# A change to a kernel

A Trainium2 kernel in raw Bass. Each change is traced through the code before it is run; then its result is given, and at the end why.

## The kernel

This version passes the check below. Parts that the changes do not touch are left out, as marked.

~~~python
from contextlib import ExitStack
import numpy as np
import concourse.bass as bass
from concourse import mybir
ALU = mybir.AluOpType
ACT = mybir.ActivationFunctionType
F32 = mybir.dt.float32
AX_X = mybir.AxisListType.X
P = 128
EPS = 1e-5
GROUP = 4
ONE = 1
TWO = 2
LAST_STAGE = 7
def wide(ap, axis, n):
    shape = list(ap.shape)
    shape[axis] = n
    return ap.broadcast_to(shape)
class Parts:
    pass
class Chain:
    def __init__(self, eng, sem, before=0, length=None):
        self.eng, self.sem, self.before, self.length, self.n = eng, sem, before, length, 0
# ... lines 24 to 27 left out
    def close(self):
        assert self.length == self.n, (self.length, self.n)
def decoder(nc, d, out):
    B, T, D = d["x"].shape
    NG = B // GROUP
    GT = GROUP * T
    KD = D // P
    NKV = d["ctx_768"].shape[1]
    DC = d["ctx_768"].shape[2]
    KB = 125
    NJ = NKV // KB
    C1 = DC - P
    XH, XD = 16, D // 16
    XU = 4
    SU = XH // XU
    HALF = P // 2
    AH, AD = 8, 64
    E = 8
    SLOTS = 2 * P
    HALVES = (2 * B * T - E) // P + E
    PAIRED = HALVES // 2
    NT = PAIRED + E // 2
    ctx = ExitStack()
    with ctx:
        def sb(name, shape, dt=F32):
            return ctx.enter_context(nc.sbuf_tensor(name, shape, dt))
        stage_sems = []
        def sem(name):
            stage_sems.append(nc.alloc_semaphore(name=name))
            return stage_sems[-1]
        counts = []
        def count(name, start=ONE):
            counts.append((sem(name), start))
            return counts[-1][0]
# ... lines 62 to 70 left out
        psum = ctx.enter_context(nc.psum_tensor("banks", [P, 8, 512], F32))
        bank = [psum[:, i, :] for i in range(8)]
# ... lines 73 to 108 left out
        early = ctx.enter_context(ExitStack())
        def first_stage(name, shape):
            return early.enter_context(nc.sbuf_tensor(name, shape, F32))
# ... lines 112 to 121 left out
        XP = 4
        x_loaded = [sem(f"x_loaded{i}") for i in range(XP)]
# ... lines 124 to 184 left out
        with nc.Block() as block:
            @block.sync
            def _(sp):
                per = B // XP
                for i in range(XP):
                    sp.dma_start(x[:, i * per:(i + 1) * per, :],
                                 d["x"][i * per:(i + 1) * per].rearrange("b t d -> t b d")).then_inc(x_loaded[i], 16)
                for dst, src in setup_loads:
                    sp.dma_start(dst, src, allow_slow_non_contiguous=True).then_inc(loads, 16)
                for dst, src in later_loads:
                    sp.dma_start(dst, src, allow_slow_non_contiguous=True).then_inc(later, 16)
            @block.gpsimd
            def _(pool):
                made = Chain(pool, const_ready)
                made(pool.memset(ident[:], 0.0))
                made(pool.affine_select(out=ident[:], in_=ident[:], compare_op=ALU.not_equal, fill=1.0,
                                        base=0, pattern=[[-1, P]], channel_multiplier=1))
                for n in range(2):
                    wt = xa[n]
                    made(pool.memset(wt.wk[C1:P, 1, :], 0.0))
                    made(pool.memset(wt.wv[C1:P, 1, :], 0.0))
            @block.vector
            def _(dve):
                for b in range(B):
                    if b % (B // XP) == 0:
                        dve.wait_ge(x_loaded[b // (B // XP)], 16)
                    residual_stats(dve, b)
                dve.wait_ge(fold_ps, 1)
                dve.tensor_tensor(w.bo[:], w.bo[:], bank[0][0:T, 0:D], ALU.add)
                dve.tensor_tensor(xa[0].post[:], xa[0].post[:], bank[3][0:T, 0:D], ALU.add)
            @block.tensor
            def _(pe):
                pe.wait_ge(loads, 16 * len(setup_loads))
                for k in range(4):
                    pe.matmul(bank[0][0:T, 0:D], wide(w.bv[:, k:k + 1], 1, T), w.o[:, k, :],
                              start=(k == 0), stop=(k == 3))
                for k in range(KD):
                    last = pe.matmul(bank[3][0:T, 0:D], wide(xa[0].bv[:, k:k + 1], 1, T), xa[0].wo[:, k, :],
                                     start=(k == 0), stop=(k == KD - 1))
                last.then_inc(fold_ps, 1)
# ... lines 225 to 277 left out
        def rows_by_head(act, by_head, ps, rows_ready):
            for n in range(2):
                turned = ps[0:1, n * D:(n + 1) * D].rearrange("o (p h d) -> o h d p", h=2, d=XD)
# ... lines 281 to 309 left out
        def make_rstd_dve(dve, chain, std_ready, std_asked, stats, rs, tmp, double, six=None, width=D):
# ... lines 311 to 314 left out
            dve.sem_inc(std_asked, 1)
# ... lines 316 to 324 left out
        env = Parts()
        env.nc, env.d, env.B, env.T, env.D, env.NG, env.GT, env.KD = (
            nc, d, B, T, D, NG, GT, KD)
        env.NKV, env.DC, env.KB, env.NJ, env.C1, env.XH, env.XD, env.AH = (
            NKV, DC, KB, NJ, C1, XH, XD, AH)
        env.AD, env.E, env.bank, env.x, env.mv, env.rstd, env.ident, env.norm_tmp = (
            AD, E, bank, x, mv, rstd, ident, norm_tmp)
        env.stat6, env.scratch, env.w, env.xa, env.sem, env.count, env.start_counts = (
            stat6, scratch, w, xa, sem, count, start_counts)
        env.psum, env.XU, env.SU, env.HALF = psum, XU, SU, HALF
        env.residual_stats, env.make_rstd_dve, env.make_rstd_act = (
            residual_stats, make_rstd_dve, make_rstd_act)
# ... lines 337 to 351 stand in the diff
        for stage in stages[:LAST_STAGE]:
            stage(env)
# ... lines 354 to 365 stand in the diff
    UNITS = GROUP * 2
    HU = H // 2
    SCORE = (bank[0], bank[1])
    TURNED, PV, OT, Y = bank[2], bank[3], bank[6], bank[7]
# ... lines 370 to 375 left out
    with ExitStack() as st:
        def sb(name, shape):
            return st.enter_context(nc.sbuf_tensor(name, shape, F32))
# ... lines 379 to 383 left out
        xn = sb("sa_xn", [T, GROUP, D])
# ... lines 385 to 395 left out
        count, flag = e.count, sem
        std_asked, std_ready = flag("sa_std_asked"), flag("sa_std_ready")
        pre = flag("sa_pre")
        xn_ready = count("sa_xn_ready")
        xT_ps = count("sa_xT_ps")
        xT_ready = count("sa_xT_ready")
# ... lines 402 to 425 left out
        with nc.Block() as block:
            @block.sync
            def _(sp):
                for b in range(B):
                    sp.wait_ge(c_read, ONE + least(b - CROWS + 1))
                    rows_of = e.d["ctx_768"][b].rearrange("(j p) c -> p j c", p=e.KB)
                    for at in (slice(0, R16), slice(R16, e.KB)):
                        sp.dma_start(crows[at, b % CROWS], rows_of[at]).then_inc(c_loaded[b % CROWS], 16)
            @block.tensor
            def _(pe):
                def job(g, r, j, n):
                    to = JOB[n % 2]
                    if j == "xT":
                        pe.wait_ge(xn_ready, ONE + g * GROUP + GROUP)
# ... lines 440 to 444 left out
                    if j in ("q", "k"):
                        wt, done, ready, to = (w.q, q_ps, q_ready, JOB[0]) if j == "q" else \
                                              (w.k, k_ps, k_ready, JOB[1])
                        if n == 0:
                            pe.wait_ge(xT_ready, ONE + g * KD + KD)
# ... lines 450 to 667 left out
        HALF = 2.0 ** -0.5
# ... lines 669 to 674 left out
            def _(pool):
                e.fold_wide(pool, wide_ready)
            @block.tensor
            def _(pe):
                e.fold_pe(pe, wide_ready)
                e.bias_rows(pe, 0, bank[2], rows_ps)
                pe.wait_ge(rows_ready, 4)
                e.bias_cols(pe, rows, bank[3], cols_ps)
# ... lines 683 to 724 left out
def context_writer(e, layer, first, n, tag, sb):
    nc, sem, bank, ident, d = e.nc, e.sem, e.bank, e.ident, e.d
    H, HD, KB, NJ, NKV, DC, C1, VH = e.XH, e.XD, e.KB, e.NJ, e.NKV, e.DC, e.C1, e.VH
    D = e.D
# ... lines 729 to 737 left out
    halves = sb(tag + "halves", [P, 2, 2, 2, NKV + 1], F32R)
# ... lines 739 to 772 left out
    def sync(sp):
        sp.wait_ge(preset, PRESETS)
        for i in range(min(n, LOADS)):
            load(sp, i)
        done = LOADS
        for i in range(n):
            if layer == 1:
                while done < min(n, i + 2 + LOADS):
                    load(sp, done)
                    done += 1
            store(sp, i)
            if layer == 0 and i + LOADS < n:
                load(sp, i + LOADS)
    def stored(sp):
        for r in range(2):
            sp.wait_ge(k_stored[r], 16 * ((n + 1 - r) // 2))
            sp.wait_ge(v_stored[r], 16 * ((n + 1 - r) // 2))
# ... lines 790 to 797 left out
    def project(pe, i):
# ... lines 799 to 808 left out
        for js, to, done, ready in ((range(2), V01[i % 2], v01_ps, v01_ready),
                                    (range(2, NJ), V2[i % 2], v2_ps, v2_ready)):
            pe.wait_ge(ready, ONE + least(i - 1))
            for j in js:
                at = j % 2 * D
# ... lines 814 to 817 left out
    def tensor(pe, i):
        if layer == 1:
            if i == 0:
                turn(pe, 0)
            if i + 1 < n:
                turn(pe, i + 1)
        project(pe, i)
    def all_read(pe):
        pe.wait_ge(k_low, ONE + 2 * n)
        pe.wait_ge(v01_ready, ONE + n)
        pe.wait_ge(v2_ready, ONE + n)
# ... lines 829 to 852 left out
    def presets(dve):
        dve.memset(v[:], 0.0).then_inc(preset, 1)
        dve.wait_ge(preset, 1)
        dve.memset(v[:, :, :, :, HD:VH], 1.0).then_inc(preset, 1)
        for r in range(2):
            dve.tensor_scalar(halves[:, r, :, :, NKV], ident[:, 0:4].rearrange("p (m l) -> p m l", l=2),
                              0.0, None, ALU.mult).then_inc(preset, 1)
        if layer == 0:
            dve.memset(ctxT[C1:P, :, 1, :], 0.0).then_inc(preset, 1)
        else:
            dve.memset(cnat[:, :, :, DC:CW], 0.0).then_inc(preset, 1)
    def norm(dve, i):
        r = i % LOADS
        dve.wait_ge(ctx_loaded[r], 32 * (i // LOADS) + 32)
        for j in range(NJ):
            row = (first + i) * NJ + j
# ... lines 869 to 887 left out
    c.sync, c.stored, c.tensor, c.all_read = sync, stored, tensor, all_read
    c.scalar, c.presets, c.vector = scalar, presets, vector
    return c
def project_context(e):
    nc, sem, bank = e.nc, e.sem, e.bank
    B = e.B
    with ExitStack() as st:
        def sb(name, shape, dt=F32):
            return st.enter_context(nc.sbuf_tensor(name, shape, dt))
# ... lines 897 to 905 left out
            def _(sp):
                c.sync(sp)
                c.stored(sp)
            @block.tensor
            def _(pe):
                for i in range(B):
                    c.tensor(pe, i)
                    if i == HEADS:
                        pe.wait_ge(fold_chain, e.FOLDS)
                        e.bias_rows(pe, 1, bank[0], rows_ps)
                    if i == COLS:
                        pe.wait_ge(rows_ready, 4)
                        e.bias_cols(pe, rows, bank[1], cols_ps)
            @block.scalar
            def _(act):
                for i in range(B):
                    c.scalar(act, i)
                    if i == ASK:
                        e.make_rstd_act(act, c_std, c_asked, ctmp)
                    if i == HEADS:
                        act.wait_ge(fold_chain, e.FOLDS)
                        e.weights_by_head(act, 1)
                        act.wait_ge(rows_ps, 1)
                        e.rows_by_head(act, rows, bank[0], rows_ready)
                    if i == COLS:
                        act.wait_ge(cols_ps, 1)
                        e.bias_by_head(act, 1, bank[1])
            @block.vector
            def _(dve):
                c.presets(dve)
                for i in range(B):
                    c.vector(dve, i)
                    if i == ASK:
                        chain = Chain(dve, c_chain)
                        e.make_rstd_dve(dve, chain, c_std, c_asked, e.cmv, e.crstd[:], ctmp, False, e.cstat, e.DC)
                        e.fold_dve(dve, fold_chain)
def cross_attention(e, layer):
    nc, sem, psum, bank, x, mv, rstd, ident, d = e.nc, e.sem, e.psum, e.bank, e.x, e.mv, e.rstd, e.ident, e.d
    T, D, B, NG, KD, H, HD = e.T, e.D, e.B, e.NG, e.KD, e.XH, e.XD
    KB, NJ, NKV = e.KB, e.NJ, e.NKV
    HU, SU, HALF = e.XU, e.SU, e.HALF
# ... lines 947 to 951 left out
    SS = SU * NJ
    VW, VH = P // HU, e.VH
# ... lines 954 to 957 left out
    RING = 4
# ... lines 959 to 961 left out
    with ExitStack() as st:
        def sb(name, shape, dt=F32):
            return st.enter_context(nc.sbuf_tensor(n_ + name, shape, dt))
        def count(name):
            return e.count(n_ + name)
        def flag(name):
            return sem(n_ + name)
        xn = sb("xn", [T, D])
# ... lines 970 to 985 left out
        zeroed, made = flag("zeroed"), flag("made")
# ... lines 987 to 989 left out
        xn_ready, xT_ps, xT_ready = count("xn_ready"), count("xT_ps"), count("xT_ready")
# ... lines 991 to 1004 left out
        with nc.Block() as block:
            @block.sync
            def _(sp):
                def load_keys(g, s, half):
# ... lines 1009 to 1013 left out
                    for h in range(2):
                        for again in range(2):
                            at = h * HALF + again * 2 * HD
# ... lines 1017 to 1030 left out
                def load_query(g, s):
# ... lines 1032 to 1034 left out
                    for h in range(2):
                        for l in range(2):
                            for again in range(2):
                                at = h * HALF + (2 * l + again) * HD
# ... lines 1039 to 1060 left out
            def _(pe):
# ... lines 1062 to 1111 left out
                def values(g, u):
# ... lines 1113 to 1117 left out
                    for c in range(NJ):
                        for j in range(HU):
                            at = (c * H + q * HU + j) * VH
# ... lines 1121 to 1145 left out
                def group(g, is_first, last):
                    for i in range(NU * NJ):
                        u, c = divmod(i, NJ)
                        s, at = divmod(i, SS)
# ... lines 1150 to 1180 left out
            def _(act):
                e.make_rstd_act(act, std_ready, std_asked, e.norm_tmp)
                def copy_xT(g, s):
# ... lines 1184 to 1186 left out
                    act.activation(xnT[:].rearrange("p k t -> p (k t)"), JOB[:, 0:KD * T],
                                   ACT.Copy).then_inc(xT_ready, 1)
# ... lines 1189 to 1204 left out
                def group(g, is_first, last):
                    for i in range(NU * NJ):
                        u, c = divmod(i, NJ)
                        s, at = divmod(i, SS)
# ... lines 1209 to 1225 left out
            def _(pool):
                def make_diag(g, u):
                    pool.wait_ge(max_done, ONE + g * (2 * NU) + 2 * (u + 1))
                    pool.wait_ge(st_ps, ONE + since(g, NU * NJ, NJ * (u - RING + 1)))
                    pool.tensor_tensor(diag[:, u % RING], wide(ident[0:T, 0:T].unsqueeze(1), 1, HU),
                                      wide(mx[:, u % RING, :].unsqueeze(2), 2, T), ALU.mult).then_inc(diag_ready, 1)
                def add_post(g, s):
                    b = g * GROUP + s
                    pool.wait_ge(xn_ready, ONE + b + 1)
# ... lines 1235 to 1256 left out
            def _(dve):
                dve.memset(v[:, :, VROW:], 0.0).then_inc(made, 1)
                chain = Chain(dve, pre)
                e.make_rstd_dve(dve, chain, std_ready, std_asked, mv, rstd[:], e.norm_tmp, layer == 1, e.stat6)
                dve.tensor_scalar(ones[:], ident[0:T, 0:KB], 0.0, 1.0, ALU.mult, ALU.add).then_inc(made, 1)
                def norm_x(g, s):
                    b = g * GROUP + s
                    dve.wait_ge(xT_ps, ONE + b)
                    dve.tensor_scalar(xn[:], x[:, b, :], mv[:, b, 0:1], rstd[:, bass.ds(b, 1)],
                                      ALU.subtract, ALU.mult).then_inc(xn_ready, 1)
                def split_q(g, s):
# ... lines 1268 to 1270 left out
                    dve.tensor_tensor(q_all[:], JOB[:, 0:KD * T].rearrange("p (m t) -> p m t", t=T),
                                      wide(a.bq[:].unsqueeze(2), 2, T), ALU.add).then_inc(q_ready, 1)
# ... lines 1273 to 1305 left out
                def group(g, is_first, last):
                    for i in range(NU * NJ):
                        u, c = divmod(i, NJ)
                        s, at = divmod(i, SS)
# ... lines 1310 to 1333 left out
def experts(e, layer):
    nc, sem, bank, x, mv, rstd, ident, d = e.nc, e.sem, e.bank, e.x, e.mv, e.rstd, e.ident, e.d
    T, D, B, NG, GT, KD, E = e.T, e.D, e.B, e.NG, e.GT, e.KD, e.E
    n_ = f"f{layer}_"
    w1_d, w2_d = d[f"L{layer}_ffn_w1"], d[f"L{layer}_ffn_w2"]
    FF = w1_d.shape[2]
    NF = FF // P
    BIG = 3.0e38
    SLOTS = e.SLOTS
# ... lines 1343 to 1349 stand in the diff
        def count(name, start=ONE):
# ... lines 1351 to 1358 stand in the diff
        xn_ready, xT_ps, xT_ready = count("xn_ready"), count("xT_ps"), count("xT_ready")
# ... lines 1360 to 1369 stand in the diff
            logit = tmp("logit", [T, B, E])
            iota_i = tmp("iota_i", [T, NI], mybir.dt.int32)
            iota = tmp("iota", [T, NI])
            before = tmp("before", [T, T])
            ones = tmp("ones", [T, T])
            t0, one1, one2 = tmp("t0", [T, B, E]), tmp("one1", [T, B, E]), tmp("one2", [T, B, E])
            both = tmp("both", [T, B, E])
            num = tmp("num", [T, B, E])
            run = tmp("run", [T, 2, B, E])
            top = tmp("top", [T, 6, B])
            steps = tmp("steps", [T, E, STEPS])
            tiles = tmp("tiles", [T, 2, E])
            tend = tmp("tend", [T, 2, 2, E])
            jump = tmp("jump", [T, E])
# ... lines 1384 to 1390 stand in the diff
            with nc.Block() as block:
                @block.sync
                def _(sp):
                    gate = d["L0_ffn_gate_w"] if layer == 0 else d["router_T"]
                    with nc.allow_non_contiguous_dma(reason="eight columns of the gate"):
# ... lines 1396 to 1411 stand in the diff
                    made(pool.iota(iota_i[:], pattern=[[1, NI]], base=0, channel_multiplier=0))
                    made(pool.memset(ones[:], 1.0))
# ... lines 1414 to 1421 stand in the diff
                    def turn_in(g):
                        pe.wait_ge(xn_ready, ONE + g * GROUP + GROUP)
                        if g >= 2:
                            pe.wait_ge(xT_ready, ONE + (g - 1) * KD)
# ... lines 1426 to 1430 left out
                    def gate(g):
                        pe.wait_ge(xT_ready, ONE + (g + 1) * KD)
# ... lines 1433 to 1441 left out
                    for g in range(NG):
                        if g + 1 < NG:
                            turn_in(g + 1)
                        gate(g)
                    pe.wait_ge(chosen, 1)
                    pe.wait_ge(const_made, 4)
# ... lines 1448 to 1453 stand in the diff
                    for g in range(NG):
                        for k in range(KD):
                            act.wait_ge(xT_ps, ONE + g * KD + k + 1)
                            if g >= 2:
                                act.wait_ge(logit_ps, ONE + g - 1)
                            act.activation(xTg[:, g % 2, k, :], bank[g % 2 * KD + k][:, 0:GT], ACT.Copy)\
                               .then_inc(xT_ready, 1)
                    act.wait_ge(exp_asked, 1)
                    act.activation(top[:, 2, :], top[:, 2, :], ACT.Exp).then_inc(exp_done, 1)
                @block.vector
                def _(dve):
# ... lines 1465 to 1467 left out
                    def normed(g):
                        for s in range(GROUP):
                            b = g * GROUP + s
                            dve.tensor_scalar(xn[:, b, :], x[:, b, :], mv[:, b, 0:1], rstd[:, b:b + 1],
                                              ALU.subtract, ALU.mult).then_inc(xn_ready, 1)
# ... lines 1473 to 1481 left out
                    normed(0)
                    normed(1)
                    for g in range(NG):
                        if g + 2 < NG:
# ... lines 1486 to 1494 stand in the diff
                    def first_of_max(values, value, index, onehot):
                        link(dve.tensor_reduce(top[:, value, :], values, AX_X, ALU.max))
                        link(dve.tensor_tensor(t0[:], values, over_experts(value), ALU.is_equal))
                        link(dve.tensor_scalar(t0[:], t0[:], -float(E), float(E), ALU.mult, ALU.add))
                        link(dve.tensor_tensor(t0[:], t0[:], iw, ALU.add))
                        link(dve.tensor_reduce(top[:, index, :], t0[:], AX_X, ALU.min))
                        link(dve.tensor_tensor(onehot[:], iw, over_experts(index), ALU.is_equal))
# ... lines 1502 to 1506 left out
                    dve.sem_inc(chosen, 1)
                    link(dve.tensor_tensor(top[:, 2, :], top[:, 3, :], top[:, 0, :], ALU.subtract))
                    dve.sem_inc(exp_asked, 1)
# ... lines 1510 to 1516 left out
                    at, step = 0, 1
                    while step < B:
# ... lines 1519 to 1521 left out
                        at, step = 1 - at, 2 * step
# ... lines 1523 to 1556 left out
                    link(dve.tensor_tensor(num[:], run[:, at], num[:], ALU.subtract))
                    nf = num[:].rearrange("t b n -> t (b n)")
                    link(dve.tensor_tensor(nf, nf, bank[6][0:T, 0:B * E], ALU.add))
                    link(dve.tensor_tensor(far[:], num[:], wide(pairs.unsqueeze(1), 1, B), ALU.is_ge))
                    link(dve.tensor_tensor(far[:], far[:], wide(jump[:].unsqueeze(1), 1, B), ALU.mult))
                    link(dve.tensor_tensor(num[:], num[:], wide(single.unsqueeze(1), 1, B), ALU.add))
                    link(dve.tensor_tensor(num[:], num[:], far[:], ALU.add))
# ... lines 1564 to 1570 stand in the diff
        x_slots = tile_sb("x_slots", [P, 2, NS, D])
        xT = tile_sb("xT", [P, 2, KD, SLOTS])
        w1 = tile_sb("w1", [P, 2, KD, FF])
        w2 = tile_sb("w2", [P, 2, NF, D])
        b1 = tile_sb("b1", [P, 2, NF])
# ... lines 1576 to 1594 stand in the diff
                for r in range(2):
                    tile(i * 2 + r, i, r)
            for n in range((PAIRED - 1) // 2 * 2, NT):
# ... lines 1598 to 1625 stand in the diff
                    sp.wait_ge(y_ready, TWO + n - 1)
                    expert = sp.value_load(owner[0:1, bass.ds(n, 1)], min_val=0, max_val=E - 1)
                    one = bass.ds(expert, 1)
                    sp.dma_start(w1[:, r], w1_d[one].rearrange("o (k p) f -> p (o k) f", p=P))\
                      .then_inc(w_loaded[r], 16)
                    sp.dma_start(w2[:, r], w2_d[one].rearrange("o (k p) n -> p (o k) n", p=P))\
                      .then_inc(w_loaded[r], 16)
                    if layer == 0:
# ... lines 1634 to 1661 stand in the diff
                            at = (k * NS + j) * P
                            last = pe.transpose(bank[0][:, at:at + P], x_slots[:, r, j, k * P:(k + 1) * P],
                                                ident[:])
                    last.then_inc(turned, 1)
                def tile(n, i, r):
                    width = halves(n) * P
# ... lines 1668 to 1675 left out
                    if after(n, i, r):
                        turn(*after(n, i, r))
                    pe.wait_ge(y_ready, TWO + n - 1)
                    for j in range(halves(n)):
                        for f in range(NF):
                            if j == 0:
                                pe.wait_ge(h_raw if layer == 0 else h_ready, ONE + n * NF + f + 1)
# ... lines 1683 to 1692 stand in the diff
            def _(act):
                def copy_xT(n, i, r):
                    act.wait_ge(turned, TWO + n + 1)
                    width = halves(n) * P
                    act.activation(xT[:, r, :, 0:width],
                                   bank[0][:, 0:KD * SLOTS].rearrange("p (k s) -> p k s", s=SLOTS)[:, :, 0:width],
                                   ACT.Copy).then_inc(xT_copied, 1)
                def tile(n, i, r):
                    width = halves(n) * P
                    for f in range(NF):
                        act.wait_ge(up_ps, ONE + n * NF + f + 1)
                        act.wait_ge(down_ps, ONE + n)
                        if layer == 0:
                            act.activation(hT[:, f, 0:width], bank[1 + f % 3][:, 0:width], ACT.Gelu,
                                           bias=b1[:, r, f:f + 1]).then_inc(h_raw, 1)
                        else:
# ... lines 1709 to 1717 stand in the diff
            def _(dve):
                def tile(n, i, r):
                    width = halves(n) * P
                    if layer == 1:
                        for f in range(NF):
# ... lines 1723 to 1726 left out
                    dve.wait_ge(y_free, TWO + n - 1)
                    for j in range(halves(n)):
                        ps = bank[4 + 2 * r + j][:, 0:D]
                        if layer == 0:
                            last = dve.tensor_tensor(y[:, r, j, :], ps, b2[:, r, :], ALU.add)
# ... lines 1732 to 1750 stand in the diff
                @block.sync
                def _(sp):
                    late.sync(sp)
# ... lines 1754 to 1793 stand in the diff
    EE = 512
    NE = EE // P
    with ExitStack() as st:
        def sb(name, shape):
            return st.enter_context(nc.sbuf_tensor("ga_" + name, shape, F32))
        def count(name):
            return e.count("ga_" + name)
        def flag(name):
            return sem("ga_" + name)
        rstd1 = sb("rstd1", [T, B])
        xn = sb("xn", [T, GROUP, D])
# ... lines 1805 to 1813 left out
        xn_ready, xT_ps, xT_ready = count("xn_ready"), count("xT_ps"), count("xT_ready")
# ... lines 1815 to 1824 left out
        with nc.Block() as block:
            @block.tensor
            def _(pe):
                def turn_in(g):
                    pe.wait_ge(xn_ready, ONE + g * GROUP + GROUP)
# ... lines 1830 to 1840 left out
                def base(g):
                    pe.wait_ge(xT_ready, ONE + g * KD + KD)
# ... lines 1843 to 1855 left out
                def scores(g):
                    pe.wait_ge(qk_ready, ONE + g * 2 + 2)
                    for s in range(GROUP):
                        at = slice(s * T, (s + 1) * T)
                        last = pe.matmul(bank[3][0:T, at], kT[:, at], qT[:, at], start=True, stop=True)
                    last.then_inc(a_ps, 1)
                def attend(g):
                    pe.wait_ge(a_ready, ONE + g + 1)
                    pe.wait_ge(v_ready, ONE + g * GROUP + GROUP)
                    for m in range(NE):
                        if m >= 2:
                            pe.wait_ge(u_ready, ONE + g * NE + m + 1)
                        for s in range(GROUP):
                            at = slice(s * T, (s + 1) * T)
# ... lines 1870 to 1913 left out
            def _(act):
                e.make_rstd_act(act, std1, asked1, e.norm_tmp)
                e.make_rstd_act(act, std2, asked2, e.norm_tmp)
                def copy_xT(g):
                    for k in range(KD):
# ... lines 1919 to 1921 left out
                        act.activation(xnT[:, g % 2, k, :], bank[k][:, 0:GT], ACT.Copy).then_inc(xT_ready, 1)
                def silu_z(g):
                    act.wait_ge(z_ps, ONE + g + 1)
                    act.wait_ge(qk_ready, ONE + g * 2)
                    act.activation(zT[:], bank[2][:, 0:GT], ACT.Silu, bias=w.b_in_u[:, 8:9]).then_inc(z_ready, 1)
# ... lines 1927 to 1934 left out
                def relu(g):
                    act.wait_ge(a_ps, ONE + g + 1)
                    act.wait_ge(av_ps, ONE + g * NE)
                    act.activation(aT[:], bank[3][0:T, 0:GT], ACT.Relu, scale=1.0 / T).then_inc(a_relu, 1)
# ... lines 1939 to 1958 left out
            def _(pool):
                for g in range(NG):
                    pool.wait_ge(xn1_ready, ONE + g * GROUP + GROUP)
                    pool.tensor_tensor(xn1[:], xn1[:], wide(w.b_out[:].unsqueeze(1), 1, GROUP), ALU.add)\
                        .then_inc(xn1_based, 1)
# ... lines 1964 to 2055 left out
~~~

## The check

Each version is built for the chip and then run in the instruction-level simulator with its race detector on. The run must end, and the outputs must be finite and agree with the reference within bounds. A version can fail by a data race, a semaphore race, a deadlock, NaN or inf, wrong values, a read of memory that it has not written, or a refusal by the build. The simulator fills memory that was never written with NaN and refuses most reads of bytes that still belong to an earlier tile. The race detector takes semaphore waits and drains, with what follows from them, as order. Queue order serves between TensorE's matmuls and transposes, except in the row-tile case below; on another engine it does not order a compute instruction's write after an earlier compute instruction's read, whatever the distance. It also counts as data races, when nothing orders them, two engines on one PSUM bank and 32-partition quadrant, reads included; two matmuls from different row tiles of one tiling mode into one bank and quadrant; and two Pool instructions in which different Q7 cores both read or both write the same 16 partitions, the cores being counted from each operand's start partition. A wait on an engine's compute instruction covers its earlier compute instructions. Most reads of SBUF or PSUM bytes last written under another tensor's name are refused, padding included.

## Change 1, to the kernel above

~~~diff
--- before.py
+++ after.py
@@ -337,15 +337,16 @@
         env.k_halves = nc.dram_tensor("k_halves", [B, 2, 2, P, NKV + 1], F32, kind="Internal").ap()
         env.v_rows = nc.dram_tensor("v_rows", [B, P, NJ * XH * (XD + 1)], F32, kind="Internal").ap()
         env.q_halves = nc.dram_tensor("q_halves", [2, 2, 2, P, T], F32, kind="Internal").ap()
-        slot_x = nc.dram_tensor("slot_x", [(NT + PAIRED) * P, D], F32, kind="Internal").ap()
-        slot_y = nc.dram_tensor("slot_y", [(NT + PAIRED) * P, D], F32, kind="Internal").ap()
+        env.x_rows = nc.dram_tensor("x_rows", [ONE + B * T, D], F32, kind="Internal").ap()
+        env.y_rows = nc.dram_tensor("y_rows", [ONE + 2 * B * T + (NT + PAIRED) * P, D], F32, kind="Internal").ap()
+        env.out = out
         env.cstat = cstat
         env.cmv, env.crstd, env.VH = cmv, crstd, XD + 1
         env.fold_wide, env.fold_pe, env.fold_dve, env.FOLDS = fold_wide, fold_pe, fold_dve, FOLDS
         env.bias_rows, env.rows_by_head, env.bias_cols = bias_rows, rows_by_head, bias_cols
         env.bias_by_head, env.weights_by_head = bias_by_head, weights_by_head
         env.later, env.later_n = later, 16 * len(later_loads)
-        env.slot_x, env.slot_y, env.SLOTS, env.NT, env.PAIRED = slot_x, slot_y, SLOTS, NT, PAIRED
+        env.SLOTS, env.NT, env.PAIRED = SLOTS, NT, PAIRED
         end_stage()
         stages = [self_attention, project_context, lambda e: cross_attention(e, 0), lambda e: experts(e, 0),
                   gated_attention, lambda e: cross_attention(e, 1), lambda e: experts(e, 1)]
@@ -354,12 +355,6 @@
             end_stage()
             if stage is self_attention:
                 early.close()
-        stored = sem("out_stored")
-        with nc.Block() as block:
-            @block.sync
-            def _(sp):
-                sp.dma_start(out.rearrange("b t d -> t b d"), x[:]).then_inc(stored, 16)
-                sp.wait_ge(stored, 16)
 def self_attention(e):
     nc, sem, bank, x, mv, rstd, ident, w = e.nc, e.sem, e.bank, e.x, e.mv, e.rstd, e.ident, e.w
     T, D, B, NG, GT, KD, H, HD = e.T, e.D, e.B, e.NG, e.GT, e.KD, e.AH, e.AD
@@ -1343,7 +1338,10 @@
     NS = SLOTS // P
     NT, PAIRED = e.NT, e.PAIRED
     STEPS = -(-B * T // SLOTS)
-    NI = max(NT, STEPS, E)
+    NQ = NS * PAIRED + NT - PAIRED
+    NI = max(NT, STEPS, E, P)
+    ROUND = 1.5 * 2.0 ** 23
+    PARTS = 4
     with ExitStack() as st:
         def sb(name, shape, dt=F32):
             return st.enter_context(nc.sbuf_tensor(n_ + name, shape, dt))
@@ -1351,8 +1349,8 @@
             return e.count(n_ + name, start)
         def flag(name):
             return sem(n_ + name)
-        xn = sb("xn", [T, B, D])
-        where = sb("where", [T, 2, B], mybir.dt.uint32)
+        came = sb("came", [P, NQ], mybir.dt.uint32)
+        goes = sb("goes", [P, NQ], mybir.dt.uint32)
         share = sb("share", [T, 2, B])
         owner = sb("owner", [1, NT], mybir.dt.int32)
         gate_loads, std_asked, std_ready, pre = flag("gate_loads"), flag("std_asked"), flag("std_ready"), flag("pre")
@@ -1360,10 +1358,11 @@
         logit_ps, logit_read = count("logit_ps"), count("logit_read")
         const_made, exp_asked, exp_done = flag("const_made"), flag("exp_asked"), flag("exp_done")
         top_chain, chosen, rank_ps = flag("top_chain"), flag("chosen"), flag("rank_ps")
-        cleared = flag("cleared")
+        rows_out, spread, slots_ps = flag("rows_out"), flag("spread"), flag("slots_ps")
         with ExitStack() as inner:
             def tmp(name, shape, dt=F32):
                 return inner.enter_context(nc.sbuf_tensor(n_ + name, shape, dt))
+            xn = tmp("xn", [T, B, D])
             xTg = tmp("xTg", [P, 2, KD, GT])
             gw = tmp("gate_w", [P, KD, E])
             gb = tmp("gate_b", [T, E])
@@ -1384,7 +1383,13 @@
             far = tmp("far", [T, B, E])
             own = tmp("own", [1, 2, NT, E])
             own1 = tmp("own1", [1, 3, NT])
-            zero = tmp("zero", [P, 7 * D]) if layer == 0 else None
+            zero = tmp("zero", [1, D])
+            row_i = tmp("row_i", [T, 2, B], mybir.dt.int32)
+            row = tmp("row", [T, 2 * B])
+            column, line = tmp("column", [T, 2 * B]), tmp("line", [T, 2 * B])
+            is_column, is_line = tmp("is_column", [T, 2 * B, NQ]), tmp("is_line", [T, 2 * B, P])
+            lower = tmp("lower", [P, NQ])
+            spare_i, spare = tmp("spare_i", [P, NQ], mybir.dt.int32), tmp("spare", [P, NQ])
             with_bias = layer == 0
             gate_dmas = 2 if with_bias else 1
             e.start_counts()
@@ -1396,16 +1401,13 @@
                         sp.dma_start(gw[:], gate.rearrange("(k p) n -> p k n", p=P)).then_inc(gate_loads, 16)
                     if with_bias:
                         sp.dma_start(gb[:], d["L0_ffn_gate_b"].partition_broadcast(T)).then_inc(gate_loads, 16)
-                    if layer == 0:
-                        sp.wait_ge(const_made, 5)
-                        rows_ = e.slot_x.rearrange("(p r) c -> p (r c)", p=P)
-                        width = (NT + PAIRED) * D
-                        n = 0
-                        for at in range(0, width, 7 * D):
-                            w_ = min(7 * D, width - at)
-                            sp.dma_start(rows_[:, at:at + w_], zero[:, 0:w_]).then_inc(cleared, 16)
-                            n += 1
-                        sp.wait_ge(cleared, 16 * n)
+                    sp.wait_ge(const_made, 7)
+                    sp.dma_start(e.x_rows[0:ONE], zero[:]).then_inc(rows_out, 16)
+                    for g in range(NG):
+                        sp.wait_ge(xn_ready, ONE + g * GROUP + GROUP)
+                        sp.dma_start(e.x_rows[ONE + g * GT:ONE + (g + 1) * GT].rearrange("(s t) c -> t s c", t=T),
+                                     xn[:, g * GROUP:(g + 1) * GROUP, :]).then_inc(rows_out, 16)
+                    sp.wait_ge(rows_out, 16 * (NG + 1))
                 @block.gpsimd
                 def _(pool):
                     made = Chain(pool, const_made)
@@ -1414,8 +1416,9 @@
                     made(pool.memset(before[:], 1.0))
                     made(pool.affine_select(out=before[:], in_=before[:], compare_op=ALU.is_gt, fill=0.0,
                                             base=0, pattern=[[1, T]], channel_multiplier=-1))
-                    if layer == 0:
-                        made(pool.memset(zero[:], 0.0))
+                    made(pool.iota(row_i[:], pattern=[[B * T, 2], [T, B]], base=ONE, channel_multiplier=1))
+                    made(pool.iota(spare_i[:], pattern=[[P, NQ]], base=ONE + 2 * B * T, channel_multiplier=1))
+                    made(pool.memset(zero[:], 0.0))
                 @block.tensor
                 def _(pe):
                     pe.wait_ge(gate_loads, 16 * gate_dmas)
@@ -1448,6 +1451,13 @@
                     marks = both[:].rearrange("t b n -> t (b n)")
                     pe.matmul(bank[6][0:T, 0:B * E], before[:], marks, start=True, stop=True)
                     pe.matmul(bank[7][0:T, 0:B * E], ones[:], marks, start=True, stop=True).then_inc(rank_ps, 1)
+                    pe.wait_ge(xT_ready, ONE + NG * KD)
+                    for n in range(2 * B):
+                        if n % (2 * B // PARTS) == 0:
+                            pe.wait_ge(spread, n // (2 * B // PARTS) + 1)
+                        last = pe.matmul(bank[0][:, 0:NQ], is_line[:, n, :], is_column[:, n, :],
+                                         start=(n == 0), stop=(n == 2 * B - 1))
+                    last.then_inc(slots_ps, 1)
                 @block.scalar
                 def _(act):
                     e.make_rstd_act(act, std_ready, std_asked, e.norm_tmp)
@@ -1486,9 +1496,11 @@
                             normed(g + 2)
                         read_logits(g)
                     dve.wait_ge(logit_read, ONE + NG)
-                    dve.wait_ge(const_made, 4)
+                    dve.wait_ge(const_made, 6)
                     link = Chain(dve, top_chain)
                     link(dve.tensor_copy(iota[:], iota_i[:]))
+                    link(dve.tensor_copy(spare[:], spare_i[:]))
+                    link(dve.tensor_copy(row[:], row_i[:].rearrange("t c b -> t (c b)")))
                     iw = wide(iota[:, 0:E].unsqueeze(1), 1, B)
                     def over_experts(row):
                         return wide(top[:, row, :].unsqueeze(2), 2, E)
@@ -1564,7 +1576,31 @@
                     for c, onehot in enumerate((one1, one2)):
                         link(dve.tensor_tensor(t0[:], num[:], onehot[:], ALU.mult))
                         link(dve.tensor_reduce(top[:, c, :], t0[:], AX_X, ALU.add))
-                        link(dve.tensor_copy(where[:, c, :], top[:, c, :]))
+                    slot = top[:, 0:2, :].rearrange("t c b -> t (c b)")
+                    link(dve.tensor_scalar(column[:], slot, 1.0 / P, 0.5 / P - 0.5, ALU.mult, ALU.add))
+                    link(dve.tensor_scalar(column[:], column[:], ROUND, None, ALU.add))
+                    link(dve.tensor_scalar(column[:], column[:], -ROUND, None, ALU.add))
+                    link(dve.scalar_tensor_tensor(out=line[:], in0=column[:], scalar=-float(P), in1=slot,
+                                                  op0=ALU.mult, op1=ALU.add))
+                    per = 2 * B // PARTS
+                    for n in range(PARTS):
+                        at = slice(n * per, (n + 1) * per)
+                        link(dve.tensor_tensor(is_line[:, at], wide(iota[:, 0:P].unsqueeze(1), 1, per),
+                                               wide(line[:, at].unsqueeze(2), 2, P), ALU.is_equal))
+                        link(dve.tensor_tensor(is_column[:, at], wide(iota[:, 0:NQ].unsqueeze(1), 1, per),
+                                               wide(column[:, at].unsqueeze(2), 2, NQ), ALU.is_equal))
+                        link(dve.tensor_tensor(is_column[:, at], is_column[:, at],
+                                               wide(row[:, at].unsqueeze(2), 2, NQ), ALU.mult))
+                        dve.sem_inc(spread, 1)
+                    dve.wait_ge(slots_ps, 1)
+                    link(dve.scalar_tensor_tensor(out=spare[:], in0=bank[0][:, 0:NQ], scalar=0.5, in1=spare[:],
+                                                  op0=ALU.is_lt, op1=ALU.mult))
+                    link(dve.tensor_tensor(spare[:], spare[:], bank[0][:, 0:NQ], ALU.add))
+                    link(dve.tensor_copy(goes[:], spare[:]))
+                    link(dve.tensor_scalar(lower[:], bank[0][:, 0:NQ], B * T + 0.5, -float(B * T), ALU.is_gt,
+                                           ALU.mult))
+                    link(dve.tensor_tensor(lower[:], lower[:], bank[0][:, 0:NQ], ALU.add))
+                    link(dve.tensor_copy(came[:], lower[:]))
         tiles_done = st.enter_context(ExitStack())
         def tile_sb(name, shape, dt=F32):
             return tiles_done.enter_context(nc.sbuf_tensor(n_ + name, shape, dt))
@@ -1576,19 +1612,14 @@
         b2 = tile_sb("b2", [P, 2, D])
         hT = tile_sb("hT", [P, NF, SLOTS])
         y = tile_sb("y", [P, 2, NS, D])
-        SENT = 8
-        scattered = [flag(f"scattered{i}") for i in range(SENT)]
         w_loaded = [flag("w_even"), flag("w_odd")]
         x_loaded = [flag("x_even"), flag("x_odd")]
-        y_stored, y_free = flag("y_stored"), count("y_free", TWO)
+        y_stored, y_free = [flag("y_even_stored"), flag("y_odd_stored")], count("y_free", TWO)
         turned, y_ready = count("turned", TWO), count("y_ready", TWO)
         xT_copied = count("xT_copied")
         up_ps, h_raw, h_ready = count("up_ps"), count("h_raw"), count("h_ready")
         down_ps = count("down_ps")
         W_DMAS = 4 if layer == 0 else 2
-        NOW = 14
-        if layer == 0:
-            early = context_writer(e, 1, 0, NOW, "c_", tile_sb)
         e.start_counts()
         def all_tiles(eng, tile):
             with eng.Fori(0, (PAIRED - 1) // 2) as i:
@@ -1598,28 +1629,40 @@
                 tile(n, n // 2, n % 2)
         def halves(n):
             return 1 if type(n) is int and n >= PAIRED else NS
-        def first_row(n):
-            return n * SLOTS if halves(n) == NS else PAIRED * SLOTS + (n - PAIRED) * P
+        def slots_of(n, j):
+            return NS * n + j if halves(n) == NS else NS * PAIRED + n - PAIRED
+        def loaded(n, i, r):
+            return i * (16 * NS) + 16 * NS if halves(n) == NS else sum(16 * halves(m) for m in range(r, n + 1, 2))
         def after(n, i, r):
             return None if type(n) is int and n + 1 == NT else (n + 1, i + r, 1 - r)
         with nc.Block() as block:
             @block.gpsimd
             def _(pool):
-                for i in range(2 * B):
-                    b, c = divmod(i, 2)
-                    if i >= SENT:
-                        pool.wait_ge(scattered[i % SENT], 16 * (i // SENT))
-                    pool.indirect_dma_start(
-                        out=e.slot_x, out_offset=bass.IndirectOffsetOnAxis(ap=where[:, c, b:b + 1], axis=0),
-                        in_=xn[:, b, :], in_offset=None).then_inc(scattered[i % SENT], 16)
-                def tile(n, i, r):
+                def gather(n):
+                    pool.wait_ge(turned, TWO + max(n - 1, 0))
+                    for j in range(halves(n)):
+                        at = slots_of(n, j)
+                        pool.indirect_dma_start(
+                            out=x_slots[:, n % 2, j, :], out_offset=None, in_=e.x_rows,
+                            in_offset=bass.IndirectOffsetOnAxis(ap=came[:, at:at + 1], axis=0))\
+                            .then_inc(x_loaded[n % 2], 16)
+                def scatter(n):
                     pool.wait_ge(y_ready, TWO + n + 1)
-                    js = halves(n)
-                    pool.dma_start(e.slot_y[bass.ds(first_row(n), js * P), :].rearrange("(j p) c -> p j c", p=P),
-                                   y[:, r, 0:js]).then_inc(y_stored, 16)
-                    pool.wait_ge(y_stored, n * 16 + 16)
-                    pool.sem_inc(y_free, 1)
-                all_tiles(pool, tile)
+                    for j in range(halves(n)):
+                        at = slots_of(n, j)
+                        pool.indirect_dma_start(
+                            out=e.y_rows, out_offset=bass.IndirectOffsetOnAxis(ap=goes[:, at:at + 1], axis=0),
+                            in_=y[:, n % 2, j, :], in_offset=None).then_inc(y_stored[n % 2], 16)
+                gather(0)
+                gather(1)
+                for n in range(NT):
+                    if n + 2 < NT:
+                        gather(n + 2)
+                    scatter(n)
+                    if n >= 1:
+                        pool.wait_ge(y_stored[(n - 1) % 2], sum(16 * halves(m) for m in range((n - 1) % 2, n, 2)))
+                        pool.sem_inc(y_free, 1)
+                pool.wait_ge(y_stored[(NT - 1) % 2], sum(16 * halves(m) for m in range((NT - 1) % 2, NT, 2)))
             @block.sync
             def _(sp):
                 def weights(n, i, r):
@@ -1634,28 +1677,15 @@
                         sp.dma_start(b1[:, r], d["L0_b1_cols"][one].rearrange("o p f -> p (o f)"))\
                           .then_inc(w_loaded[r], 16)
                         sp.dma_start(b2[:, r], wide(d["L0_ffn_b2"][one], 0, P)).then_inc(w_loaded[r], 16)
-                def rows_in(n, i, r):
-                    sp.wait_ge(turned, TWO + n - 1)
-                    js = halves(n)
-                    sp.dma_start(x_slots[:, r, 0:js], e.slot_x[bass.ds(first_row(n), js * P), :].rearrange(
-                        "(j p) c -> p j c", p=P)).then_inc(x_loaded[r], 16)
                 def tile(n, i, r):
                     if after(n, i, r):
-                        rows_in(*after(n, i, r))
                         weights(*after(n, i, r))
                 weights(0, 0, 0)
-                if layer == 0:
-                    early.sync(sp)
-                for r in range(SENT):
-                    sp.wait_ge(scattered[r], 16 * (2 * B // SENT))
-                rows_in(0, 0, 0)
                 all_tiles(sp, tile)
-                if layer == 0:
-                    early.stored(sp)
             @block.tensor
             def _(pe):
                 def turn(n, i, r):
-                    pe.wait_ge(x_loaded[r], i * 16 + 16)
+                    pe.wait_ge(x_loaded[r], loaded(n, i, r))
                     pe.wait_ge(xT_copied, ONE + n)
                     for k in range(KD):
                         for j in range(halves(n)):
@@ -1683,10 +1713,6 @@
                             last = pe.matmul(bank[4 + 2 * r + j][:, 0:D], hT[:, f, j * P:(j + 1) * P],
                                              w2[:, r, f, :], start=(f == 0), stop=(f == NF - 1))
                     last.then_inc(down_ps, 1)
-                if layer == 0:
-                    for m in range(NOW):
-                        early.tensor(pe, m)
-                    early.all_read(pe)
                 turn(0, 0, 0)
                 all_tiles(pe, tile)
             @block.scalar
@@ -1709,9 +1735,6 @@
                             act.activation(hT[:, f, 0:width], bank[1 + f % 3][:, 0:width], ACT.Relu).then_inc(h_raw, 1)
                     if after(n, i, r):
                         copy_xT(*after(n, i, r))
-                if layer == 0:
-                    for m in range(NOW):
-                        early.scalar(act, m)
                 copy_xT(0, 0, 0)
                 all_tiles(act, tile)
             @block.vector
@@ -1732,19 +1755,14 @@
                         else:
                             last = dve.tensor_copy(y[:, r, j, :], ps)
                     last.then_inc(y_ready, 1)
-                if layer == 0:
-                    early.presets(dve)
-                    for m in range(NOW):
-                        early.vector(dve, m)
                 all_tiles(dve, tile)
-        RING = 8
+        RING = 3
+        tiles_done.close()
+        near = sb("near", [T, RING, 2, GROUP, D])
+        collected = [flag(f"collected{i}") for i in range(RING)]
+        added, out_stored = flag("added"), flag("out_stored")
         if layer == 0:
-            tiles_done.close()
-        near = sb("near", [T, RING, 2, D])
-        collected = [flag(f"collected{i}") for i in range(RING)]
-        added = flag("added")
-        if layer == 0:
-            late = context_writer(e, 1, NOW, B - NOW, "d_", sb)
+            late = context_writer(e, 1, 0, B, "d_", sb)
             e.start_counts()
         with nc.Block() as block:
             if layer == 0:
@@ -1754,40 +1772,45 @@
                     late.stored(sp)
                 @block.tensor
                 def _(pe):
-                    for m in range(B - NOW):
+                    for m in range(B):
                         late.tensor(pe, m)
                 @block.scalar
                 def _(act):
-                    for m in range(B - NOW):
+                    for m in range(B):
                         late.scalar(act, m)
+            else:
+                @block.sync
+                def _(sp):
+                    for g in range(NG):
+                        sp.wait_ge(added, 2 * GROUP * (g + 1))
+                        sp.dma_start(e.out[g * GROUP:(g + 1) * GROUP].rearrange("b t d -> t b d"),
+                                     x[:, g * GROUP:(g + 1) * GROUP, :]).then_inc(out_stored, 16)
+                    sp.wait_ge(out_stored, 16 * NG)
             @block.gpsimd
             def _(pool):
-                for b in range(B):
-                    if b >= RING:
-                        pool.wait_ge(added, 2 * (b - RING + 1))
+                for g in range(NG):
+                    if g >= RING:
+                        pool.wait_ge(added, 2 * GROUP * (g - RING + 1))
                     for c in range(2):
-                        pool.indirect_dma_start(
-                            out=near[:, b % RING, c, :], out_offset=None, in_=e.slot_y,
-                            in_offset=bass.IndirectOffsetOnAxis(ap=where[:, c, b:b + 1], axis=0))\
-                            .then_inc(collected[b % RING], 16)
+                        first = ONE + c * (B * T) + g * GT
+                        pool.dma_start(near[:, g % RING, c], e.y_rows[first:first + GT].rearrange(
+                            "(s t) d -> t s d", t=T)).then_inc(collected[g % RING], 16)
             @block.vector
             def _(dve):
                 link = Chain(dve, added)
                 if layer == 0:
                     late.presets(dve)
                 for b in range(B):
-                    dve.wait_ge(collected[b % RING], 32 * (b // RING + 1))
+                    if layer == 0:
+                        late.vector(dve, b)
+                    g, s = divmod(b, GROUP)
+                    dve.wait_ge(collected[g % RING], 32 * (g // RING + 1))
                     for c in range(2):
-                        link(dve.scalar_tensor_tensor(out=x[:, b, :], in0=near[:, b % RING, c, :],
+                        link(dve.scalar_tensor_tensor(out=x[:, b, :], in0=near[:, g % RING, c, s, :],
                                                       scalar=share[:, c, b:b + 1], in1=x[:, b, :], op0=ALU.mult,
                                                       op1=ALU.add))
                     if layer == 0:
                         e.residual_stats(dve, b)
-                        if b % 2 == 1:
-                            late.vector(dve, b // 2)
-                if layer == 0:
-                    for m in range(B // 2, B - NOW):
-                        late.vector(dve, m)
 def gated_attention(e):
     nc, sem, bank, x, mv, rstd, ident, w = e.nc, e.sem, e.bank, e.x, e.mv, e.rstd, e.ident, e.w
     T, D, B, NG, GT, KD = e.T, e.D, e.B, e.NG, e.GT, e.KD
~~~

### Trace

1. Hunks in order.
- Setup: `slot_x`/`slot_y` become `x_rows` (1+B*T rows) and `y_rows` (1+2BT+(NT+PAIRED)*P rows); `env.out` is added and the final output block goes.
- Experts constants: NQ, NI of at least 128, ROUND, PARTS.
- `where` becomes `came`/`goes` [P, NQ]; `xn` moves to the inner stack; new tmps arrive.
- Gate block: SP writes `x_rows`; Pool makes seven constants; PE accumulates 2B matmuls into bank 0; DVE builds one-hots and index tables.
- Tile block: Pool gathers and scatters; the early context writer is gone; `y_stored` is split in two.
- Last block: `near` has ring 3 by group, the late writer covers all B, and SP writes `out` in layer 1.

2. Sizes. D=256 and KD=2 fit `bank[0][:, 0:KD * SLOTS]`. B and T are not printed; B=32, T=64 serve as a trial. HALVES=39, PAIRED=19, NT=23, NQ=2*19+4=42, which equals NT+PAIRED, so `y_rows` holds every spare row: the largest index is 2BT+NQ*P, the last row.

3. Constants. The Pool order is iota_i, ones, before, affine_select, row_i, spare_i, zero: 7. DVE waits 6 before copying `row_i` and `spare_i`; SP waits 7 before reading `zero`; PE keeps 4. `dve.sem_inc(chosen, 1)` already follows a `link`, so the same shape serves `spread`. The body of Chain's call is left out.

4. x_rows. Group g is sent after `xn_ready` reaches ONE+4g+4. Its view `(s t) c -> t s c` puts token (b,t) at row 1+b*T+t. Row 0 comes from `zero`, so all 1+BT rows are written. `sp.wait_ge(rows_out, 16 * (NG + 1))` counts every DMA before `xn` is freed, and before the next block gathers.

5. Is the floor exact? slot=128q+r gives q+r/128+1/256-1/2. r=0 gives q-0.496 and r=127 gives q+0.496; both round to q. Adding 1.5*2^23 and subtracting it are separate instructions with an F32 result between. `line` is slot-128q. The old first row of tile n was 256n, or 256*PAIRED+128(n-PAIRED); `slots_of` gives the same columns.

6. Matmuls. `is_line[:, n, :]` [T,128] against `is_column[:, n, :]` [T,42] gives [128,42]. Slots are unique, so each cell is one row number or 0. Only n=0 starts, and all contract from partition 0. `spread` value k covers slices of 16: n=0 needs 1, n=16 needs 2, n=48 needs 4. Later DVE writes touch other slices. Could ACT still be reading bank 0? `pe.wait_ge(xT_ready, ONE + NG * KD)` covers its last copy. DVE reads the bank only after `slots_ps`, on the last matmul.

7. Tables. A row above BT+0.5 loses BT: BT+1 becomes 1, whose token row is right. An empty slot gives 0 in `came`, the zero row. In `goes` an empty slot keeps 1+2BT+128*col+p, distinct per slot, so no scatter repeats a destination. Values stay far below 2^24. Each DVE instruction has one PSUM input at most; outputs are in SBUF, and in-place operands match element for element.

8. DVE names. `at` was the index into `run`; it is rebound to a slice only after `run[:, at]` is used. The parameter `row` of `over_experts` shadows only inside that function.

9. Gather counts. Tile 0 adds 32 to `x_loaded[0]` and PE waits i*32+32=32. Tile 2 waits 64, tile 18 waits 320. Tile 19 is single: nine paired odd tiles make 288, plus 16 is 304, which matches its sum. Tile 22 waits 320+16+16=352, also right. The Trainium skill's DMA page warns of two DMAs in flight sharing one semaphore. Here the wait is for both halves' total, and `gather(n)` waits `turned` TWO+n-1, that is, turn(n-2) finished; turn(n-2) had consumed its full count. The same wait orders the overwrite of `x_slots[n % 2]`.

10. Can Pool's order deadlock? At n=0, gather(2) needs turn(0), which needs gather(0) only. At a middle n=10, gather(12) needs turn(10), done by PE inside tile 9 ahead of that tile's down matmuls; gather(10) was issued at n=8. PE's path there needs earlier tiles' y, whose frees came at earlier Pool trips. At n=21 and 22 there is no gather.

11. y ring. scatter(n) waits `y_ready` TWO+n+1. DVE at tile m waits `y_free` TWO+m-1, reached at Pool trip m-1 after `y_stored[(m-2)%2]` has its full sum. So at most one tile is in flight per store semaphore. The final waits cover tile 21 at trip 22 and tile 22 after the loop. `y_free` ends one lower than before; DVE's last wait, TWO+21, is still met.

12. SP in the tile block lost `rows_in`, the scattered waits and the early writer. Its weights still wait on `y_ready`. With the early writer went its `all_read` wait, which guarded banks that only that writer shared; no partner is left.

13. Last block. `near[:, g % 3, c]` takes rows 1+c*BT+g*GT onward; each such row was scattered exactly once. Group 3 waits `added` 8, both adds of four batches of group 0. DVE waits 32 per use, two DMAs. `late.vector` now comes ahead of each batch and needs only the late engines, whose loops all run B trips; `sync` and `stored` take n=B generically. Its ring sizes are not printed, but layer 1 code ran with n=14 and more.

14. Memory reuse. `tiles_done.close()` in both layers puts `near` over the tiles. PE took all gathered rows and weights and Pool waited for all stores, so no DMA outlives the block. The block boundary already carried this reuse in layer 0.

15. Output. SP waits `added` 8(g+1), reads group g of `x`, and ends on 16*NG. No later write touches that group.

16. Space. Inner gains is_line 32 KiB and is_column 10.5 KiB, with xn 32 KiB moved and zero down from 7 KiB. The tile stack loses xn and the context buffers; `near` grows 8 KiB where 32 KiB of xn left. The persistent total is hidden, so no sum can be formed; the old peak with xn, tiles and writer together seems comparable.

17. Forecast: no fault found. The riskiest access is the gather into `x_slots[:, n % 2]`, closed by `pool.wait_ge(turned, TWO + max(n - 1, 0))` and the full sum in `loaded`. What stays open is space and the hidden lines. A pass is expected.

Verdict before the run: it passes the check (chance of passing: 82 in 100).

### Result

The version passed the check. It also gave the right result on a Trainium2 chip.

## Why change 1 passed

A near version failed with a data race:

~~~text
RaceCondition: Single-core race (core 0)
WRITE(y_rows) without proper synchronization with prior op WRITE(y_rows) that updates f0_y_even_stored to 16, but this WRITE only waited on f0_y_even_stored >= 0 since its last clear or decrement (99 increments before that are not counted). Both are SDMA packets (numbered per (queue, engine) ring, over the whole run, in the order their producers registered them): prior is packets on SWDGE queue 0 (qPoolDynamic) engines 0,1,2,3,4,5,6,7 (#6 on engine 0); current is packets on SWDGE queue 0 (qPoolDynamic) engines 8,9,10,11,12,13,14,15 (#11 on engine 0): the two DMAs spray these bytes over their e [cut]
[cut]
~~~

From that version to this one (the hunks that bear on the fault; 4 others are left out):

~~~diff
--- before.py
+++ after.py
@@ -339,5 +339,5 @@
         env.q_halves = nc.dram_tensor("q_halves", [2, 2, 2, P, T], F32, kind="Internal").ap()
         env.x_rows = nc.dram_tensor("x_rows", [ONE + B * T, D], F32, kind="Internal").ap()
-        env.y_rows = nc.dram_tensor("y_rows", [ONE + 2 * B * T, D], F32, kind="Internal").ap()
+        env.y_rows = nc.dram_tensor("y_rows", [ONE + 2 * B * T + (NT + PAIRED) * P, D], F32, kind="Internal").ap()
         env.out = out
         env.cstat = cstat
@@ -1417,4 +1418,5 @@
                                             base=0, pattern=[[1, T]], channel_multiplier=-1))
                     made(pool.iota(row_i[:], pattern=[[B * T, 2], [T, B]], base=ONE, channel_multiplier=1))
+                    made(pool.iota(spare_i[:], pattern=[[P, NQ]], base=ONE + 2 * B * T, channel_multiplier=1))
                     made(pool.memset(zero[:], 0.0))
                 @block.tensor
@@ -1591,5 +1594,8 @@
                         dve.sem_inc(spread, 1)
                     dve.wait_ge(slots_ps, 1)
-                    link(dve.tensor_copy(goes[:], bank[0][:, 0:NQ]))
+                    link(dve.scalar_tensor_tensor(out=spare[:], in0=bank[0][:, 0:NQ], scalar=0.5, in1=spare[:],
+                                                  op0=ALU.is_lt, op1=ALU.mult))
+                    link(dve.tensor_tensor(spare[:], spare[:], bank[0][:, 0:NQ], ALU.add))
+                    link(dve.tensor_copy(goes[:], spare[:]))
                     link(dve.tensor_scalar(lower[:], bank[0][:, 0:NQ], B * T + 0.5, -float(B * T), ALU.is_gt,
                                            ALU.mult))
~~~

The easiest break is the scatter of empty slots. `slots_ps` leaves 0 in a cell of `bank[0][:, 0:NQ]` that no token took. Had `goes` been copied from it, all empty slots of every tile would write row 0 of `e.y_rows`, and no store wait separates the scatters within a tile, or those of one tile from those of the next. The near version did that with `link(dve.tensor_copy(goes[:], bank[0][:, 0:NQ]))`.

Its message shows a WRITE(y_rows) against a prior WRITE(y_rows) that brings `f0_y_even_stored` to 16, the later one having waited only for 0. The prior is likely `scatter(0)` with j=0. The current one is likely another scatter issued soon after it; the message does not name the pair.

The passing version keeps the unordered scatters and separates their addresses. The iota gives slot (p, column) the value 1 + 2BT + 128*column + p. `ALU.is_lt` with 0.5 keeps it only where the bank holds 0, and the table is enlarged by `(NT + PAIRED) * P` rows to hold it. Filled slots carry unique token rows up to 2BT. The deciding rule comes from the message: two DMA writes of the same bytes need proper synchronization between them, such as a semaphore wait for the first. The DMA skill page agrees that nothing orders such DMAs, and asks for unique indices within one scatter.

The final reads start at row `ONE`, so no read takes the near version's row 0.

The trace in hindsight. The forecast was right. Step 7 decided it: empty slots keep "distinct per slot" rows, and step 2 bounds them: 2BT + NQ*P is the last row of `y_rows`. Recounted for the trial B=32, T=64: NQ = 38 + 4 = 42; tile 22 waits 320 + 16 + 16 = 352; `near` grows from 16 to 24 KiB. Step 17 named the gather as riskiest, while the near run broke on the scatter. Steps 3 and 6 leaned on the left-out body of `Chain`, step 12 on the writer's unseen banks, step 13 on its hidden ring sizes, step 16 on a space sum that could not be formed. The result settles these for the simulator and build, and the chip run gave the right result.

To carry over. When a store becomes an indirect scatter over padded slots, check where the empty slots go: those written by different scatters in flight together need different destination rows inside the table, and within one scatter the DMA skill page asks for unique indices.
